# A change to a kernel

A Trainium2 kernel in raw Bass. Each change is traced through the code before it is run; then its result is given, and at the end why.

## The inputs

The reference program's inputs, by name, type and shape:

~~~text
L0_attn_x: float32 [4, 512, 128]
L0_attn_Wq: float32 [128, 128]
L0_attn_Wk: float32 [128, 128]
L0_attn_Wv: float32 [128, 128]
L0_attn_Wg: float32 [128, 128]
L0_attn_Wgk1: float32 [128, 16]
L0_attn_Wgk2: float32 [16, 128]
L0_attn_bgk2: float32 [128]
L0_attn_gamma: float32 [128]
L0_attn_beta: float32 [128]
L0_attn_Wout: float32 [128, 128]
L0_ffn_w1_w: float32 [512, 128]
L0_ffn_w1_s: float32 [512]
L0_ffn_w2_w: float32 [512, 128]
L0_ffn_w2_s: float32 [512]
L0_ffn_h1_w: float32 [512, 512]
L0_ffn_h1_s: float32 [512]
L0_ffn_h2_w: float32 [512, 512]
L0_ffn_h2_s: float32 [512]
L0_ffn_w3_w: float32 [128, 512]
L0_ffn_w3_s: float32 [128]
~~~

## The kernel

This version passes the check below. Parts that the changes do not touch are left out, as marked.

~~~python
from contextlib import ExitStack
import concourse.bass as bass
from concourse import mybir
P = 128
F32 = mybir.dt.float32
F32R = mybir.dt.float32r
ALU = mybir.AluOpType
ACT = mybir.ActivationFunctionType
EPS = 1e-5
GATE_SCALE = 1.0 / 16.0
SILU_SET, GELU_SET = "silu_and_others", "gelu_and_others"
def gla_ffn_kernel(nc, x, Wq, Wk, Wv, Wg, Wgk1, Wgk2, bgk2, gamma, beta, Wout,
                   w1_w, w1_s, w2_w, w2_s, h1_w, h1_s, h2_w, h2_s, w3_w, w3_s, out):
    B, L, HID = x.shape
    RANK = Wgk1.shape[1]
    D_HID = w1_w.shape[0]
    HEADS = 16
    DH = HID // HEADS
    TILES = L // P
    OB = D_HID // P
    assert HID == P and L == 512 and DH == 8 and OB == 4
    with ExitStack() as ctx:
        def sb(name, shape, dt=F32):
            return ctx.enter_context(nc.sbuf_tensor(name, shape, dt))
        def sem(name):
            return ctx.enter_context(nc.semaphore(name))
# ... lines 27 to 31 left out
        x_hi, x_lo, f1_hi, f1_lo, lo_abs = arena(
# ... lines 33 to 41 left out
        rep_f, y = arena(
            "place_y", 4 * ROW, ("rep_f", [P, DH, P], F32, 0), ("y", [P, 4, L], F32, 0))
        x_tok = sb("x_tok", [P, B, TILES, HID])
        proj_raw = sb("proj_raw", [P, 4, HID])
        proj_hi = sb("proj_hi", [P, 5, HID], F32R)
        proj_lo = sb("proj_lo", [P, 5, HID], F32R)
# ... lines 48 to 51 left out
        wout_beta = sb("wout_beta", [P, HID])
        VECS = 4 * OB + 4
        vec_rows = sb("vec_rows", [VECS, P])
        vec_cols = sb("vec_cols", [P, VECS])
        scales = vec_cols[:, 0:4 * OB].rearrange("p (n o) -> p n o", o=OB)
        w3_col, bgk2_col, gamma_col, beta_col = (vec_cols[:, 4 * OB + n:4 * OB + n + 1] for n in range(4))
# ... lines 58 to 61 left out
        w3_hi = sb("w3_hi", [P, OB, HID], F32R)
        w3_lo = sb("w3_lo", [P, OB, HID], F32R)
        ident = sb("ident", [P, P])
        center = sb("center", [P, P])
        rep = sb("rep", [P, DH, P], F32R)
        lo_sums = sb("lo_sums", [P, 4])
        lo_any = sb("lo_any", [P, 4])
        lo_flag = sb("lo_flag", [1, 1], mybir.dt.int32)
        ones = sb("ones", [P, 1])
        half_neg = sb("half_neg", [P, TILES])
        eps = sb("eps", [P, TILES])
        kv_tok = sb("kv_tok", [P, B, TILES, 2 * HID])
# ... lines 74 to 81 stand in the diff
        o_acc = sb("o_acc", [P, L])
        o_stats = sb("o_stats", [P, TILES, 6])
        o_mv = sb("o_mv", [P, TILES, 2])
        o_var = sb("o_var", [P, TILES])
        o_rstd = sb("o_rstd", [P, TILES])
        og = sb("og", [P, L])
# ... lines 88 to 91 left out
        x2 = sb("x2", [P, TILES, HID])
        x2_hi = sb("x2_hi", [P, L], F32R)
        x2_lo = sb("x2_lo", [P, L], F32R)
        SLOTS = 3
        full = sb("full", [P, SLOTS, L])
        e_minus = sb("e_minus", [P, TILES])
        e_shift = sb("e_shift", [P, TILES])
        yT = sb("yT", [P, L])
        e_stats = sb("e_stats", [P, TILES, 6])
        e_mv = sb("e_mv", [P, TILES, 2])
        e_var = sb("e_var", [P, TILES])
        e_rstd = sb("e_rstd", [P, TILES])
# ... lines 104 to 110 stand in the diff
        vecs_ready = sem("vecs_ready")
        wout_loaded = sem("wout_loaded")
        w12_loaded = sem("w12_loaded")
        h1_loaded = sem("h1_loaded")
# ... lines 115 to 117 left out
        consts_ready = sem("consts_ready")
        rep_ready = sem("rep_ready")
        proj_hi_ready = sem("proj_hi_ready")
        proj_lo_ready = sem("proj_lo_ready")
# ... lines 122 to 133 left out
        beta_part_ready = sem("beta_part_ready")
        beta_part_added = sem("beta_part_added")
        xT_ready = sem("xT_ready")
        x_hi_ready = sem("x_hi_ready")
        x_lo_ready = sem("x_lo_ready")
        kv_ready = sem("kv_ready")
        kv_copied = sem("kv_copied")
        z_ready = sem("z_ready")
        q_ready = sem("q_ready")
        g_ready = sem("g_ready")
        q_hi_ready = sem("q_hi_ready")
        q_lo_ready = sem("q_lo_ready")
        silu_g_ready = sem("silu_g_ready")
        z_abs_ready = sem("z_abs_ready")
        z_min_ready = sem("z_min_ready")
        z_exp_ready = sem("z_exp_ready")
        z_ln_ready = sem("z_ln_ready")
        z_log_ready = sem("z_log_ready")
        gate_ready = sem("gate_ready")
        u_ready = sem("u_ready")
# ... lines 154 to 163 left out
        o_rstd_ready = sem("o_rstd_ready")
# ... lines 165 to 167 left out
        x1_ready = sem("x1_ready")
# ... lines 169 to 199 left out
        x_rows = x.rearrange("b (j p) c -> b p j c", p=P)
        out_rows = out.rearrange("b (j p) c -> b p j c", p=P)
        def tile(j):
            return slice(j * P, (j + 1) * P)
# ... lines 204 to 214 left out
        WB = len(weight_banks)
        lo_groups = [(w12_lo[:].rearrange("p n d -> p (n d)"), 2),
                     (h_lo[:, 0].rearrange("p c d -> p (c d)"), 2 + OB),
                     (h_lo[:, 1].rearrange("p c d -> p (c d)"), 2 + 2 * OB),
                     (w3_lo[:].rearrange("p c d -> p (c d)"), WB)]
# ... lines 220 to 226 left out
        def out_bank(layer, o):
            return F[((2 * o + 1) % 4, o, (o + 2) % 4)[layer]]
        def full_block(layer, o):
            if (layer, o) not in ON_POOL:
# ... lines 231 to 242 stand in the diff
                sp.dma_start(vec_rows[n * OB:(n + 1) * OB, :],
                             v.rearrange("(o p) -> o p", p=P)).then_inc(vecs_loaded, 16)
# ... lines 245 to 251 stand in the diff
            sp.dma_start(wout[:], Wout).then_inc(wout_loaded, 16)
            sp.dma_start(h_raw[:, 0], h1_w.rearrange("(o p) c -> p o c", p=P)).then_inc(h1_loaded, 16)
            sp.dma_start(h_raw[:, 1], h2_w.rearrange("(o p) c -> p o c", p=P)).then_inc(h2_loaded, 16)
            sp.dma_start(w3_raw[:], w3_w).then_inc(w3_loaded, 16)
            def store_out(b):
                sp.wait_ge(out_ready, TILES * (b + 1) + 1)
                sp.dma_start(out_rows[b], out_tok[:, b]).then_inc(out_stored, 16)
            with sp.Fori(0, B) as b:
                store_out(b)
            sp.wait_ge(out_stored, 16 * B)
        @block.gpsimd
        def _(pool):
            nc.gpsimd.memset(ident[:], 0.0).then_inc(consts_zero, 1)
            nc.gpsimd.memset(rep_f[:], 0.0).then_inc(consts_zero, 1)
            nc.gpsimd.memset(center[:], -1.0 / P).then_inc(consts_zero, 1)
            pool.wait_ge(consts_zero, 1)
            nc.gpsimd.affine_select(out=ident[:], in_=ident[:], compare_op=ALU.not_equal, fill=1.0, base=0,
                                    pattern=[[-1, P]], channel_multiplier=1).then_inc(consts_ready, 1)
            pool.wait_ge(consts_zero, 2)
            rep_v = rep_f[:].rearrange("p k (h v) -> p k h v", v=DH)
            nc.gpsimd.affine_select(out=rep_v, in_=rep_v, compare_op=ALU.not_equal, fill=1.0, base=0,
                                    pattern=[[-1, DH], [-DH, HEADS], [0, DH]],
                                    channel_multiplier=1).then_inc(consts_ready, 1)
            nc.gpsimd.memset(half_neg[:], -0.5).then_inc(consts_ready, 1)
            nc.gpsimd.memset(eps[:], EPS).then_inc(consts_ready, 1)
            nc.gpsimd.memset(ones[:], 1.0).then_inc(consts_ready, 1)
            pool.wait_ge(consts_zero, 3)
            nc.gpsimd.affine_select(out=center[:], in_=center[:], compare_op=ALU.not_equal, fill=1.0 - 1.0 / P, base=0,
                                    pattern=[[-1, P]], channel_multiplier=1).then_inc(consts_ready, 1)
            pool.wait_ge(consts_ready, 6)
            def outer_products(b, tiles):
                for j in tiles:
                    if j == 0:
                        if not (isinstance(b, int) and b == 0):
                            pool.wait_ge(uT_ready, DH * b)
                    pool.wait_ge(kv_copied, 2 * b + j // 2 + 1)
                    k_b = kv_tok[:, b, j, 0:HID].rearrange("p (h k) -> p k h", k=DH)
                    v_b = kv_tok[:, b, j, HID:2 * HID].rearrange("p (h v) -> p h v", v=DH)
                    nc.gpsimd.tensor_tensor(
# ... lines 291 to 296 stand in the diff
                    if k == 1:
                        if not (isinstance(b, int) and b == 0):
                            pool.wait_ge(oT_ready, b)
                        first = y[:, 0]
                    else:
                        pool.wait_ge(summed, (DH - 1) * b + k - 1)
                        first = o_acc[:]
                    nc.gpsimd.tensor_tensor(o_acc[:], first, y[:, k % 4], ALU.add).then_inc(summed, 1)
# ... lines 305 to 311 left out
            def e_rstd_of(b):
# ... lines 313 to 316 left out
                nc.gpsimd.tensor_tensor(e_shift[:], e_minus[:], e_rstd[:], ALU.mult).then_inc(e_shift_ready, 1)
            def rest(b, layer, o):
# ... lines 319 to 321 left out
                nc.gpsimd.tensor_tensor(lo[:, o], full_block(layer, o), hi[:, o].bitcast(F32),
                                        ALU.subtract).then_inc(pool_rested, 1)
            def first_layer(b, f, follows):
# ... lines 325 to 327 left out
                if follows:
                    sum_over_k(b + 1, (1,))
                if f is not None:
                    e_rstd_of(f)
                if follows:
                    sum_over_k(b + 1, (2,))
            def step(a, f, follows):
                sum_over_k(a, range(3, DH))
                if follows:
                    outer_products(a + 1, (0,))
                o_rstd_of(a)
                if follows:
                    outer_products(a + 1, (1, 2))
                r_rstd_of(a)
# ... lines 342 to 349 stand in the diff
            r_rstd_of(0)
            outer_products(1, (3,))
            first_layer(0, None, True)
            with pool.Fori(0, B - 2) as i:
                step(i + 1, i, True)
            step(B - 1, B - 2, False)
            e_rstd_of(B - 1)
        @block.tensor
        def _(pe):
            def three_passes(ps, wh, wl, mh, ml, start=True, stop=True, before_lo=None):
                nc.tensor.matmul(ps, wh, mh, start=start, stop=False)
                nc.tensor.matmul(ps, wl, mh, start=False, stop=False)
# ... lines 362 to 387 stand in the diff
                    last.then_inc(kv_ready, 1)
# ... lines 389 to 404 stand in the diff
                        pe.wait_ge(q_lo_ready, 1)
                    else:
                        pe.wait_ge(x2_ready, TILES * b)
                        pe.wait_ge(e_sum_ready, b)
                elif k == 1:
                    if isinstance(b, int) and b == 0:
                        pe.wait_ge(kv_copied, 1)
                    else:
                        pe.wait_ge(x2_lo_ready, b)
                else:
                    pe.wait_ge(y_ready, DH * b + k - 1)
                nc.tensor.matmul(A[k % 2][:], rep[:, k], q_hi[:, b], start=True, stop=False)
                nc.tensor.matmul(A[k % 2][:], rep[:, k], q_lo[:, b], start=False, stop=True).then_inc(q_rep_ready, 1)
            def transpose_u(b, k):
                if k == 0:
                    pe.wait_ge(u_ready, TILES * (b + 1))
                    if not (isinstance(b, int) and b == 0):
# ... lines 422 to 428 stand in the diff
                    pe.wait_ge(scanned, DH * b + k - 1)
                for j in range(TILES):
                    last = nc.tensor.transpose(A[2 + k % 2][:, tile(j)], u_tok[:, j, k], ident[:])
                last.then_inc(uT_ready, 1)
            def transpose_o(b):
                pe.wait_ge(summed, (DH - 1) * (b + 1))
                for j in range(TILES):
                    last = nc.tensor.transpose(A[2][:, tile(j)], o_acc[:, tile(j)], ident[:])
                last.then_inc(oT_ready, 1)
            def center_o(b):
                nc.tensor.matmul(A[3][:], center[:], o_acc[:], start=True, stop=True).then_inc(centered, 1)
            def project_beta(b):
# ... lines 441 to 447 stand in the diff
                for j in range(TILES):
                    last = nc.tensor.matmul(A[0][:, tile(j)], og[:, tile(j)], wout[:], start=True, stop=True)
                last.then_inc(r_ready, 1)
            def transpose_x2(b):
                for j in range(TILES):
                    pe.wait_ge(x2_ready, TILES * b + j + 1)
                    last = nc.tensor.transpose(A[1][:, tile(j)], x2[:, j], ident[:])
                last.then_inc(x2T_ready, 1)
# ... lines 456 to 462 left out
            def ffn_in(b, o, with_lo):
# ... lines 464 to 469 left out
                for n, ready in ((0, a_ready), (1, b_ready)):
                    bank = F[(2 * o + n) % 4]
# ... lines 472 to 480 left out
            def ffn_hidden(b, layer, o, with_lo):
                src_hi = hidden[layer - 1][0]
                bank = out_bank(layer, o)
# ... lines 484 to 499 left out
            def ffn_hidden_rest(b, layer, o):
                for c in range(OB):
                    pe.wait_ge(*rested(b, layer - 1, c))
                    last = nc.tensor.matmul(out_bank(layer, o)[:], h_hi[:, layer - 1, c, tile(o)],
                                            hidden[layer - 1][1][:, c], start=False, stop=(c == OB - 1))
                last.then_inc(hid_ready, 1)
            def ffn_out(b, with_lo):
# ... lines 507 to 512 left out
                for c in range(OB):
                    pe.wait_ge(*rested(b, 2, c))
                    last = nc.tensor.matmul(W3_BANK[:], w3_hi[:, c], f1_lo[:, c], start=False, stop=(c == OB - 1))
                last.then_inc(w3_ready, 1)
            def transpose_y(b):
                pe.wait_ge(yT_ready, b + 2)
                for j in range(TILES):
                    last = nc.tensor.transpose(Y_BANK[:, tile(j)], yT[:, tile(j)], ident[:])
                last.then_inc(y_tok_ready, 1)
            def weight_bank(n):
# ... lines 523 to 529 stand in the diff
                    last = nc.tensor.transpose(F[n % 4][:, tile(j)], w, ident[:])
                last.then_inc(wT_ready, 1)
            def count_lo():
                pe.wait_ge(lo_any_ready, 1)
                pe.wait_ge(wT_lo_ready, WB)
                for n in range(len(lo_groups)):
                    last = nc.tensor.matmul(F[3][0:1, 0:1], lo_any[:, n:n + 1], ones[:], start=(n == 0),
                                            stop=(n == len(lo_groups) - 1))
                last.then_inc(lo_count_ready, 1)
# ... lines 539 to 586 left out
            def rows(with_lo):
                first_layer(0, None, with_lo, True)
                with pe.Fori(0, B - 2) as i:
                    step(i + 1, i, with_lo, True)
                step(B - 1, B - 2, with_lo, False)
                for layer in (1, 2):
                    for o in range(OB):
                        ffn_hidden(B - 1, layer, o, with_lo)
                        ffn_hidden_rest(B - 1, layer, o)
                ffn_out(B - 1, with_lo)
                transpose_y(B - 1)
            pe.wait_ge(consts_ready, 1)
# ... lines 599 to 657 stand in the diff
            pe.wait_ge(setup_done, 1)
            pe.wait_ge(lo_flag_ready, 1)
            has_lo = pe.value_load(lo_flag[0:1, 0:1], min_val=0, max_val=1)
            with pe.If(has_lo):
                rows(True)
            with pe.Else():
# ... lines 664 to 697 stand in the diff
            def keep_x2(b):
                act.wait_ge(x2_ready, TILES * (b + 1))
                nc.scalar.copy(x_tok[:, b], x2[:]).then_inc(x2_kept, 1)
            def round_x2(b):
                act.wait_ge(x2T_ready, b + 1)
                if not (isinstance(b, int) and b == 0):
                    act.wait_ge(b_ready, OB * b)
                nc.scalar.copy(x2_hi[:], A[1][:]).then_inc(x2_hi_ready, 1)
            def ffn_silu(b, o):
# ... lines 707 to 711 left out
                nc.scalar.activation(full[:, o % SLOTS], F[(2 * o) % 4][:], ACT.Silu,
                                     scale=scales[:, 0, o:o + 1]).then_inc(silu_a_ready, 1)
            def ffn_round(b, o):
                act.wait_ge(f1_ready, OB * b + o + 1)
                nc.scalar.copy(f1_hi[:, o], full_block(0, o)).then_inc(f1_hi_ready, 1)
            def ffn_gelu(b, layer, o):
# ... lines 718 to 721 left out
                bank = out_bank(layer, o)
                nc.scalar.activation(hidden[layer][0][:, o], bank[:], ACT.Gelu,
                                     scale=scales[:, 1 + layer, o:o + 1]).then_inc(gelu_hi_ready, 1)
                act.wait_ge(gelu_hi_ready, n)
                nc.scalar.activation(full_block(layer, o), bank[:], ACT.Gelu,
                                     scale=scales[:, 1 + layer, o:o + 1]).then_inc(gelu_ready, 1)
# ... lines 728 to 730 left out
            def out_normalise(b):
                act.wait_ge(e_rstd_ready, b + 1)
                act.wait_ge(e_shift_ready, b + 1)
                for j in range(TILES):
                    nc.scalar.activation(out_tok[:, b, j], out_tok[:, b, j], ACT.Identity, scale=e_rstd[:, j:j + 1],
                                         bias=e_shift[:, j:j + 1]).then_inc(out_ready, 1)
# ... lines 737 to 743 left out
            def weight_bank_hi(n):
                act.wait_ge(wT_ready, n + 1)
                nc.scalar.copy(weight_banks[n][1], F[n % 4][:]).then_inc(wT_hi_ready, 1)
            def first_layer(b, f):
# ... lines 748 to 751 left out
                nc.scalar.preload_act_table_set(GELU_SET)
# ... lines 753 to 756 left out
            def step(a, f):
# ... lines 758 to 762 left out
                round_x2(a)
                ffn_gelu(f, 2, 3)
                nc.scalar.preload_act_table_set(SILU_SET)
                scale_y(f)
# ... lines 767 to 810 stand in the diff
            first_layer(0, None)
            with act.Fori(0, B - 2) as i:
                step(i + 1, i)
            step(B - 1, B - 2)
            last_row = B - 1
            for layer in (1, 2):
                for o in range(OB):
                    ffn_gelu(last_row, layer, o)
            scale_y(last_row)
# ... lines 820 to 844 stand in the diff
                if k == 0:
                    dve.wait_ge(gate_ready, b + 1)
                if k >= 2:
                    dve.wait_ge(y_ready, DH * b + k - 1)
                elif not (isinstance(b, int) and b == 0):
                    dve.wait_ge(y_ready, DH * b)
                nc.vector.tensor_tensor_scan(state[:, k % 2], gate[:, b], A[2 + k % 2][:], 0.0,
                                             ALU.mult, ALU.add).then_inc(scanned, 1)
            def read_out(b, k):
                dve.wait_ge(q_rep_ready, DH * b + k + 1)
                dve.wait_ge(scanned, DH * b + k + 1)
                if k >= 4:
                    dve.wait_ge(summed, (DH - 1) * b + max(k - 4, 1))
                elif not (isinstance(b, int) and b == 0):
                    dve.wait_ge(summed, (DH - 1) * b)
                nc.vector.tensor_tensor(y[:, k % 4], A[k % 2][:], state[:, k % 2], ALU.mult).then_inc(y_ready, 1)
            def statistics(b, bank, stats, stats_ready, mv, mv_ready, var, var_ready):
                for j in range(TILES):
                    nc.vector.bn_stats(stats[:, j], bank[:, tile(j)]).then_inc(stats_ready, 1)
# ... lines 864 to 868 left out
                nc.vector.tensor_tensor(var[:], mv[:, :, 1], eps[:], ALU.add).then_inc(var_ready, 1)
            def normalise(dst, dst_ready, bank, mv, rstd):
                for j in range(TILES):
                    nc.vector.tensor_scalar(dst[:, j], bank[:, tile(j)], mv[:, j, 0:1], rstd[:, j:j + 1],
                                            ALU.subtract, ALU.mult).then_inc(dst_ready, 1)
            def o_statistics(b):
                dve.wait_ge(oT_ready, b + 1)
                statistics(b, A[2], o_stats, o_stats_ready, o_mv, o_mv_ready, o_var,
                           o_var_ready)
# ... lines 878 to 886 stand in the diff
                                               ALU.mult).then_inc(gated, 1)
# ... lines 888 to 893 stand in the diff
                dve.wait_ge(x1_ready, TILES * (b + 1))
                statistics(b, A[0], r_stats, r_stats_ready, r_mv, r_mv_ready, r_var,
                           r_var_ready)
            def x2_normalise(b):
                dve.wait_ge(r_rstd_ready, b + 1)
                if not (isinstance(b, int) and b == 0):
                    dve.wait_ge(x2T_ready, b)
                    dve.wait_ge(x2_kept, b)
                normalise(x2, x2_ready, A[0], r_mv, r_rstd)
            def rest_of_x2(b):
                dve.wait_ge(x2_hi_ready, b + 1)
                nc.vector.tensor_tensor(x2_lo[:], A[1][:], x2_hi[:].bitcast(F32), ALU.subtract).then_inc(x2_lo_ready, 1)
            def ffn_product(b, o):
                bank = F[(2 * o + 1) % 4]
                dve.wait_ge(b_ready, OB * b + o + 1)
                dve.wait_ge(silu_a_ready, OB * b + o + 1)
                nc.vector.scalar_tensor_tensor(full_block(0, o), bank[:], scales[:, 1, o:o + 1], full[:, o % SLOTS],
                                               ALU.mult, ALU.mult).then_inc(f1_ready, 1)
            def rest(b, layer, o):
# ... lines 913 to 919 left out
                nc.vector.tensor_tensor(lo[:, o], full_block(layer, o), hi[:, o].bitcast(F32),
                                        ALU.subtract).then_inc(dve_rested, 1)
# ... lines 922 to 938 left out
            def weight_bank_lo(n):
                dve.wait_ge(wT_hi_ready, n + 1)
                _, hi, lo, _ = weight_banks[n]
                nc.vector.tensor_tensor(lo, F[n % 4][:], hi.bitcast(F32), ALU.subtract).then_inc(wT_lo_ready, 1)
# ... lines 943 to 960 left out
            def step(a, f, follows):
# ... lines 962 to 970 left out
                read_out(a, 7)
# ... lines 972 to 974 left out
                o_statistics(a)
                apply_gate(a)
                rest(f, 2, 0)
                add_x(a)
                rest(f, 2, 1)
                x2_normalise(a)
                rest(f, 2, 2)
                rest_of_x2(a)
                if follows:
                    scan(a + 1, 0)
                rest(f, 2, 3)
                if follows:
                    scan(a + 1, 1)
# ... lines 988 to 1048 stand in the diff
            flag_lo()
            dve.sem_inc(setup_done, 1)
            dve.sem_inc(out_ready, 1)
            dve.sem_inc(e_sum_ready, 1)
            dve.sem_inc(yT_ready, 1)
            scan(1, 0)
            scan(1, 1)
            first_layer(0, None, True)
            with dve.Fori(0, B - 2) as i:
                step(i + 1, i, True)
            step(B - 1, B - 2, False)
            last_row = B - 1
# ... lines 1061 to 1083 left out
~~~

## The check

Each version is built for the chip and then run in the instruction-level simulator with its race detector on. The run must end, and the outputs must be finite and agree with the reference within bounds. A version can fail by a data race, a semaphore race, a deadlock, NaN or inf, wrong values, a read of memory that it has not written, or a refusal by the build. The simulator fills memory that was never written with NaN and refuses most reads of bytes that still belong to an earlier tile.

## Change 1, to the kernel above

~~~diff
--- before.py
+++ after.py
@@ -74,8 +74,7 @@
         q_hi = sb("q_hi", [P, B, L], F32R)
         q_lo = sb("q_lo", [P, B, L], F32R)
         silu_g = sb("silu_g", [P, B, L])
-        z_a = sb("z_a", [P, L])
-        z_log = sb("z_log", [P, L])
+        z_a = sb("z_a", [P, 2, L])
         gate = sb("gate", [P, B, L])
         u_tok = sb("u_tok", [P, TILES, DH, P])
         state = sb("state", [P, 2, L])
@@ -104,7 +103,8 @@
         A = [ctx.enter_context(nc.psum_tensor(f"att{i}", [P, L], F32)) for i in range(4)]
         F = [ctx.enter_context(nc.psum_tensor(f"ffn{i}", [P, L], F32)) for i in range(4)]
         x_loaded = [sem(f"x_loaded{b}") for b in range(B)]
-        proj_loaded = sem("proj_loaded")
+        kv_w_loaded = sem("kv_w_loaded")
+        qg_w_loaded = sem("qg_w_loaded")
         gk_loaded = sem("gk_loaded")
         vecs_loaded = sem("vecs_loaded")
         vecs_turned = sem("vecs_turned")
@@ -231,12 +231,18 @@
                 return out_bank(layer, o)[:]
             return full[:, o % SLOTS]
         W3_BANK, Y_BANK = F[2], A[0]
+        X_BANK = (A[0], F[0], F[1], F[2])
+        Z_BANK = (A[3], F[3], F[0], F[1])
+        KV_BANKS = ((A[1], A[2]), (F[3], F[2]), (F[3], F[2]), (F[3], F[2]))
+        Q_BANK = (A[0], F[0], F[0], F[0])
+        G_BANK = (F[1], F[1], F[2], F[3])
+        U_ON_DVE = (2, 3)
         block = ctx.enter_context(nc.Block())
         @block.sync
         def _(sp):
             sp.dma_start(x_tok[:, 0], x_rows[0]).then_inc(x_loaded[0], 16)
-            for n, w in enumerate((Wk, Wv, Wq, Wg)):
-                sp.dma_start(proj_raw[:, n, :], w).then_inc(proj_loaded, 16)
+            for n, w in enumerate((Wk, Wv)):
+                sp.dma_start(proj_raw[:, n, :], w).then_inc(kv_w_loaded, 16)
             sp.dma_start(wgk1[:], Wgk1).then_inc(gk_loaded, 16)
             sp.dma_start(wgk2[:], Wgk2).then_inc(gk_loaded, 16)
             for n, v in enumerate((w1_s, w2_s, h1_s, h2_s)):
@@ -245,7 +251,10 @@
             for n, v in enumerate((w3_s, bgk2, gamma, beta)):
                 sp.dma_start(vec_rows[4 * OB + n:4 * OB + n + 1, :],
                              v.rearrange("(o p) -> o p", p=P)).then_inc(vecs_loaded, 16)
-            for b in range(1, B):
+            sp.dma_start(x_tok[:, 1], x_rows[1]).then_inc(x_loaded[1], 16)
+            for n, w in enumerate((Wq, Wg)):
+                sp.dma_start(proj_raw[:, 2 + n, :], w).then_inc(qg_w_loaded, 16)
+            for b in range(2, B):
                 sp.dma_start(x_tok[:, b], x_rows[b]).then_inc(x_loaded[b], 16)
             for n, w in enumerate((w1_w, w2_w)):
                 sp.dma_start(w12_raw[:, n], w.rearrange("(o p) c -> p o c", p=P)).then_inc(w12_loaded, 16)
@@ -291,6 +300,10 @@
                         u_tok[:, j].rearrange("p k (h v) -> p k h v", v=DH),
                         v_b.unsqueeze(1).to_broadcast([P, DH, HEADS, DH]),
                         k_b.unsqueeze(3).to_broadcast([P, DH, HEADS, DH]), ALU.mult).then_inc(u_ready, 1)
+            def log_gate(b):
+                pool.wait_ge(z_min_ready, b + 1)
+                pool.wait_ge(z_ln_ready, b + 1)
+                nc.gpsimd.tensor_tensor(gate[:, b], gate[:, b], z_a[:, b % 2], ALU.subtract).then_inc(z_log_ready, 1)
             def sum_over_k(b, ks):
                 for k in ks:
                     pool.wait_ge(y_ready, DH * b + k + 1)
@@ -342,8 +355,14 @@
                 if follows:
                     outer_products(a + 1, (3,))
                 first_layer(a, f, follows)
-            outer_products(0, range(TILES))
-            sum_over_k(0, range(1, DH))
+            outer_products(0, [j for j in range(TILES) if j not in U_ON_DVE])
+            log_gate(0)
+            log_gate(1)
+            sum_over_k(0, (1,))
+            log_gate(2)
+            sum_over_k(0, (2, 3))
+            log_gate(3)
+            sum_over_k(0, range(4, DH))
             outer_products(1, (0,))
             o_rstd_of(0)
             outer_products(1, (1, 2))
@@ -362,26 +381,26 @@
                 if before_lo is not None:
                     pe.wait_ge(*before_lo)
                 return nc.tensor.matmul(ps, wh, ml, start=False, stop=stop)
-            def front_banks(b):
-                return A if b == 0 else F
             def transpose_x(b):
                 pe.wait_ge(x_loaded[b], 16)
-                if b >= 2:
-                    pe.wait_ge(q_lo_ready, b)
-                for j in range(TILES):
-                    last = nc.tensor.transpose(front_banks(b)[0][:, tile(j)], x_tok[:, b, j, :], ident[:])
+                for j in range(TILES):
+                    last = nc.tensor.transpose(X_BANK[b][:, tile(j)], x_tok[:, b, j, :], ident[:])
                 last.then_inc(xT_ready, 1)
             def project_kv(b):
-                pe.wait_ge(x_hi_ready, b + 1)
-                pe.wait_ge(x_lo_ready, b + 1)
+                if b == 0:
+                    pe.wait_ge(x_hi_ready, 1)
+                    pe.wait_ge(x_lo_ready, 1)
+                    pe.wait_ge(proj_lo_ready, 1)
                 kv_h = proj_hi[:, 0:2, :].rearrange("p n c -> p (n c)")
                 kv_l = proj_lo[:, 0:2, :].rearrange("p n c -> p (n c)")
                 for pair in range(2):
-                    if b >= 2:
+                    if b == 1:
+                        pe.wait_ge(*((z_min_ready, 2), (x_lo_ready, 4))[pair])
+                    elif b >= 2:
                         pe.wait_ge(kv_copied, 2 * (b - 1) + pair + 1)
                     for half in range(2):
                         t = tile(2 * pair + half)
-                        ps = front_banks(b)[1 + pair][:, half * 2 * HID:(half + 1) * 2 * HID]
+                        ps = KV_BANKS[b][pair][:, half * 2 * HID:(half + 1) * 2 * HID]
                         nc.tensor.matmul(ps, x_hi[:, b, t], kv_h, start=True, stop=False)
                         nc.tensor.matmul(ps, x_hi[:, b, t], kv_l, start=False, stop=False)
                         last = nc.tensor.matmul(ps, x_lo[:, b, t], kv_h, start=False, stop=True)
@@ -389,16 +408,19 @@
             def project(b, n, bank, ready):
                 three_passes(bank[:], proj_hi[:, n], proj_lo[:, n], x_hi[:, b], x_lo[:, b]).then_inc(ready, 1)
             def project_z(b):
-                if b == 0:
-                    pe.wait_ge(proj_lo_ready, 2)
-                if b >= 2:
-                    pe.wait_ge(z_log_ready, b)
-                project(b, 4, front_banks(b)[3], z_ready)
+                pe.wait_ge(proj_lo_ready, 2)
+                pe.wait_ge(x_lo_ready, b + 1)
+                project(b, 4, Z_BANK[b], z_ready)
             def project_q(b):
-                project(b, 2, front_banks(b)[0], q_ready)
+                pe.wait_ge(proj_lo_ready, 3)
+                if b == 1:
+                    pe.wait_ge(z_min_ready, 3)
+                elif b >= 2:
+                    pe.wait_ge(q_lo_ready, b)
+                project(b, 2, Q_BANK[b], q_ready)
             def project_g(b):
-                pe.wait_ge(*((q_lo_ready, B), (kv_copied, 2 * B - 1), (kv_copied, 2 * B), (z_log_ready, B))[b])
-                project(b, 3, F[b], g_ready)
+                pe.wait_ge(*((z_min_ready, 4), (beta_part_added, 1), (kv_copied, 2 * B), (kv_copied, 2 * B - 1))[b])
+                project(b, 3, G_BANK[b], g_ready)
             def replicate_q(b, k):
                 if k == 0:
                     if isinstance(b, int) and b == 0:
@@ -422,7 +444,7 @@
                         pe.wait_ge(o_stats_ready, TILES * b)
                 elif k == 1:
                     if isinstance(b, int) and b == 0:
-                        pe.wait_ge(z_log_ready, 1)
+                        pe.wait_ge(z_min_ready, 1)
                     else:
                         pe.wait_ge(gated, b)
                 else:
@@ -441,7 +463,7 @@
                 pe.wait_ge(silu_g_ready, b + 1)
                 pe.wait_ge(wout_beta_ready, 1)
                 for j in range(TILES):
-                    last = nc.tensor.matmul(F[b][:, tile(j)], silu_g[:, b, tile(j)], wout_beta[:], start=True, stop=True)
+                    last = nc.tensor.matmul(G_BANK[b][:, tile(j)], silu_g[:, b, tile(j)], wout_beta[:], start=True, stop=True)
                 last.then_inc(beta_part_ready, 1)
             def project_out(b):
                 pe.wait_ge(gated, b + 1)
@@ -523,7 +545,7 @@
                 blocks, _, _, loaded = weight_banks[n]
                 pe.wait_ge(*loaded)
                 if n < 4:
-                    pe.wait_ge(beta_part_added, n + 1)
+                    pe.wait_ge(*((q_lo_ready, B), (beta_part_added, 2), (beta_part_added, 3), (beta_part_added, 4))[n])
                 else:
                     pe.wait_ge(wT_lo_ready, n - 3)
                 for j, w in enumerate(blocks):
@@ -599,59 +621,51 @@
             transpose_x(0)
             pe.wait_ge(gk_loaded, 32)
             nc.tensor.transpose(A[3][0:RANK, 0:P], wgk1[:], ident[:]).then_inc(gk1T_ready, 1)
-            pe.wait_ge(vecs_loaded, 16 * 8)
-            nc.tensor.transpose(A[1][:, 0:VECS], vec_rows[:], ident[0:VECS, 0:VECS]).then_inc(vecs_turned, 1)
+            project_kv(0)
             pe.wait_ge(gk1T_copied, 1)
             nc.tensor.matmul(A[3][:, P:2 * P], wgk1T[:], wgk2[:], start=True, stop=True).then_inc(gk12_ready, 1)
-            pe.wait_ge(vecs_ready, 1)
-            pe.wait_ge(proj_lo_ready, 1)
-            project_kv(0)
-            project_q(0)
+            pe.wait_ge(vecs_loaded, 16 * 8)
+            nc.tensor.transpose(F[3][:, 0:VECS], vec_rows[:], ident[0:VECS, 0:VECS]).then_inc(vecs_turned, 1)
             project_z(0)
             transpose_x(1)
+            pe.wait_ge(vecs_ready, 1)
+            project_q(0)
+            project_z(1)
+            transpose_x(2)
+            transpose_u(0, 0)
+            transpose_u(0, 1)
             pe.wait_ge(rep_ready, 1)
             replicate_q(0, 0)
             replicate_q(0, 1)
-            project_kv(1)
-            project_z(1)
-            project_q(1)
-            transpose_u(0, 0)
-            transpose_u(0, 1)
-            transpose_x(2)
-            project_kv(2)
             project_z(2)
-            project_q(2)
-            for k in (2, 3):
+            transpose_x(3)
+            for k in range(2, DH):
                 transpose_u(0, k)
                 replicate_q(0, k)
-            transpose_x(3)
-            project_kv(3)
-            project_z(3)
-            project_q(3)
-            for k in (4, 5, 6):
-                transpose_u(0, k)
-                replicate_q(0, k)
-            for b in range(B):
-                project_g(b)
-            transpose_u(0, 7)
-            replicate_q(0, 7)
-            for b in range(B):
-                project_beta(b)
-            weight_bank(0)
-            weight_bank(1)
+                if k == 3:
+                    project_z(3)
+                elif k == 4:
+                    project_kv(1)
+                elif k == 5:
+                    project_q(1)
+                elif k == 6:
+                    project_g(0)
+            project_kv(2)
             transpose_o(0)
             center_o(0)
-            weight_bank(2)
-            weight_bank(3)
-            weight_bank(4)
+            project_beta(0)
+            project_q(2)
             project_out(0)
-            weight_bank(5)
-            weight_bank(6)
-            weight_bank(7)
+            project_kv(3)
+            project_q(3)
+            for b in range(1, B):
+                project_g(b)
+            weight_bank(0)
+            for b in range(1, B):
+                project_beta(b)
             transpose_x2(0)
-            weight_bank(8)
-            weight_bank(9)
-            weight_bank(10)
+            for n in range(1, WB):
+                weight_bank(n)
             count_lo()
             transpose_u(1, 0)
             transpose_u(1, 1)
@@ -664,34 +678,33 @@
                 rows(False)
         @block.scalar
         def _(act):
-            def front_banks(b):
-                return A if b == 0 else F
             def round_x(b):
                 act.wait_ge(xT_ready, b + 1)
-                nc.scalar.copy(x_hi[:, b], front_banks(b)[0][:]).then_inc(x_hi_ready, 1)
+                nc.scalar.copy(x_hi[:, b], X_BANK[b][:]).then_inc(x_hi_ready, 1)
             def copy_kv(b):
                 for pair in range(2):
                     act.wait_ge(kv_ready, 2 * b + pair + 1)
                     nc.scalar.copy(kv_tok[:, b, 2 * pair:2 * pair + 2, :].rearrange("p j c -> p (j c)"),
-                                   front_banks(b)[1 + pair][:]).then_inc(kv_copied, 1)
+                                   KV_BANKS[b][pair][:]).then_inc(kv_copied, 1)
             def round_q(b):
                 act.wait_ge(q_ready, b + 1)
-                nc.scalar.copy(q_hi[:, b], front_banks(b)[0][:]).then_inc(q_hi_ready, 1)
+                nc.scalar.copy(q_hi[:, b], Q_BANK[b][:]).then_inc(q_hi_ready, 1)
             def log_part(b):
                 act.wait_ge(z_ready, b + 1)
-                if b >= 1:
-                    act.wait_ge(z_log_ready, b)
-                nc.scalar.activation(z_a[:], front_banks(b)[3][:], ACT.Abs, bias=bgk2_col).then_inc(z_abs_ready, 1)
+                if b >= 2:
+                    act.wait_ge(z_log_ready, b - 1)
+                z = z_a[:, b % 2]
+                nc.scalar.activation(z, Z_BANK[b][:], ACT.Abs, bias=bgk2_col).then_inc(z_abs_ready, 1)
                 act.wait_ge(z_abs_ready, b + 1)
-                nc.scalar.activation(z_a[:], z_a[:], ACT.Exp, scale=-1.0).then_inc(z_exp_ready, 1)
+                nc.scalar.activation(z, z, ACT.Exp, scale=-1.0).then_inc(z_exp_ready, 1)
                 act.wait_ge(z_exp_ready, b + 1)
-                nc.scalar.activation(z_a[:], z_a[:], ACT.Ln, bias=1.0).then_inc(z_ln_ready, 1)
+                nc.scalar.activation(z, z, ACT.Ln, bias=1.0).then_inc(z_ln_ready, 1)
             def gates(b):
                 act.wait_ge(z_log_ready, b + 1)
-                nc.scalar.activation(gate[:, b], z_log[:], ACT.Exp, scale=GATE_SCALE).then_inc(gate_ready, 1)
+                nc.scalar.activation(gate[:, b], gate[:, b], ACT.Exp, scale=GATE_SCALE).then_inc(gate_ready, 1)
             def silu_of_g(b):
                 act.wait_ge(g_ready, b + 1)
-                nc.scalar.activation(silu_g[:, b], F[b][:], ACT.Silu).then_inc(silu_g_ready, 1)
+                nc.scalar.activation(silu_g[:, b], G_BANK[b][:], ACT.Silu).then_inc(silu_g_ready, 1)
             def fold_beta():
                 act.wait_ge(wout_loaded, 16)
                 nc.scalar.activation(wout_beta[:], wout[:], ACT.Identity, scale=beta_col).then_inc(wout_beta_ready, 1)
@@ -767,44 +780,47 @@
                 first_layer(a, f)
             nc.scalar.preload_act_table_set("natural_log_exp_and_others")
             round_x(0)
-            act.wait_ge(proj_loaded, 64)
-            nc.scalar.copy(proj_hi[:, 0:4], proj_raw[:]).then_inc(proj_hi_ready, 1)
+            act.wait_ge(kv_w_loaded, 32)
+            nc.scalar.copy(proj_hi[:, 0:2], proj_raw[:, 0:2]).then_inc(proj_hi_ready, 1)
             act.wait_ge(gk1T_ready, 1)
             nc.scalar.copy(wgk1T[:], A[3][0:RANK, 0:P]).then_inc(gk1T_copied, 1)
-            act.wait_ge(vecs_turned, 1)
-            nc.scalar.copy(vec_cols[:], A[1][:, 0:VECS]).then_inc(vecs_ready, 1)
+            act.wait_ge(consts_ready, 2)
+            nc.scalar.copy(rep[:], rep_f[:]).then_inc(rep_ready, 1)
+            copy_kv(0)
             act.wait_ge(gk12_ready, 1)
             nc.scalar.copy(proj_hi[:, 4], A[3][:, P:2 * P]).then_inc(proj_hi_ready, 1)
-            copy_kv(0)
-            round_q(0)
+            act.wait_ge(vecs_turned, 1)
+            nc.scalar.copy(vec_cols[:], F[3][:, 0:VECS]).then_inc(vecs_ready, 1)
             act.wait_ge(vecs_ready, 1)
             log_part(0)
+            act.wait_ge(qg_w_loaded, 32)
+            nc.scalar.copy(proj_hi[:, 2:4], proj_raw[:, 2:4]).then_inc(proj_hi_ready, 1)
             round_x(1)
-            act.wait_ge(consts_ready, 2)
-            nc.scalar.copy(rep[:], rep_f[:]).then_inc(rep_ready, 1)
             gates(0)
+            round_q(0)
+            log_part(1)
+            round_x(2)
+            gates(1)
+            log_part(2)
+            round_x(3)
+            gates(2)
+            log_part(3)
+            copy_kv(1)
+            gates(3)
+            nc.scalar.preload_act_table_set(SILU_SET)
+            fold_beta()
+            round_q(1)
+            silu_of_g(0)
+            copy_kv(2)
+            round_q(2)
+            copy_kv(3)
+            round_q(3)
             for b in range(1, B):
-                copy_kv(b)
-                log_part(b)
-                round_q(b)
-                gates(b)
-                if b + 1 < B:
-                    round_x(b + 1)
-            fold_beta()
-            for b in range(B):
                 silu_of_g(b)
             weight_bank_hi(0)
-            weight_bank_hi(1)
-            weight_bank_hi(2)
-            weight_bank_hi(3)
-            weight_bank_hi(4)
-            weight_bank_hi(5)
-            weight_bank_hi(6)
-            weight_bank_hi(7)
             round_x2(0)
-            weight_bank_hi(8)
-            weight_bank_hi(9)
-            weight_bank_hi(10)
+            for n in range(1, WB):
+                weight_bank_hi(n)
             act.wait_ge(g_ready, B)
             for n in range(len(lo_groups)):
                 sum_lo(n)
@@ -820,25 +836,25 @@
             out_normalise(last_row)
         @block.vector
         def _(dve):
-            def front_banks(b):
-                return A if b == 0 else F
             def rest_of_x(b):
                 dve.wait_ge(x_hi_ready, b + 1)
-                nc.vector.tensor_tensor(x_lo[:, b], front_banks(b)[0][:], x_hi[:, b].bitcast(F32),
+                nc.vector.tensor_tensor(x_lo[:, b], X_BANK[b][:], x_hi[:, b].bitcast(F32),
                                         ALU.subtract).then_inc(x_lo_ready, 1)
+            def outer_product(j):
+                dve.wait_ge(kv_copied, j // 2 + 1)
+                k_b = kv_tok[:, 0, j, 0:HID].rearrange("p (h k) -> p k h", k=DH)
+                v_b = kv_tok[:, 0, j, HID:2 * HID].rearrange("p (h v) -> p h v", v=DH)
+                nc.vector.tensor_tensor(
+                    u_tok[:, j].rearrange("p k (h v) -> p k h v", v=DH),
+                    v_b.unsqueeze(1).to_broadcast([P, DH, HEADS, DH]),
+                    k_b.unsqueeze(3).to_broadcast([P, DH, HEADS, DH]), ALU.mult).then_inc(u_ready, 1)
             def min_z(b):
-                bank = front_banks(b)[3]
                 dve.wait_ge(z_abs_ready, b + 1)
-                nc.vector.tensor_scalar(bank[:], bank[:], bgk2_col, 0.0, ALU.add, ALU.min).then_inc(z_min_ready, 1)
-            def log_gate(b):
-                dve.wait_ge(z_min_ready, b + 1)
-                dve.wait_ge(z_ln_ready, b + 1)
-                if b >= 1:
-                    dve.wait_ge(gate_ready, b)
-                nc.vector.tensor_tensor(z_log[:], front_banks(b)[3][:], z_a[:], ALU.subtract).then_inc(z_log_ready, 1)
+                nc.vector.tensor_scalar(gate[:, b], Z_BANK[b][:], bgk2_col, 0.0, ALU.add,
+                                        ALU.min).then_inc(z_min_ready, 1)
             def rest_of_q(b):
                 dve.wait_ge(q_hi_ready, b + 1)
-                nc.vector.tensor_tensor(q_lo[:, b], front_banks(b)[0][:], q_hi[:, b].bitcast(F32),
+                nc.vector.tensor_tensor(q_lo[:, b], Q_BANK[b][:], q_hi[:, b].bitcast(F32),
                                         ALU.subtract).then_inc(q_lo_ready, 1)
             def scan(b, k):
                 dve.wait_ge(uT_ready, DH * b + k + 1)
@@ -878,9 +894,11 @@
             def add_beta_part(b):
                 dve.wait_ge(beta_part_ready, b + 1)
                 row = x_tok[:, b].rearrange("p j c -> p (j c)")
-                nc.vector.tensor_tensor(row, F[b][:], row, ALU.add).then_inc(beta_part_added, 1)
+                nc.vector.tensor_tensor(row, G_BANK[b][:], row, ALU.add).then_inc(beta_part_added, 1)
             def apply_gate(b):
                 dve.wait_ge(centered, b + 1)
+                if isinstance(b, int) and b == 0:
+                    dve.wait_ge(silu_g_ready, 1)
                 if not (isinstance(b, int) and b == 0):
                     dve.wait_ge(r_ready, b)
                 nc.vector.scalar_tensor_tensor(og[:], A[3][:], gamma_col, silu_g[:, b], ALU.mult,
@@ -888,6 +906,8 @@
             def add_x(b):
                 dve.wait_ge(r_ready, b + 1)
                 dve.wait_ge(o_rstd_ready, b + 1)
+                if isinstance(b, int) and b == 0:
+                    dve.wait_ge(beta_part_added, 1)
                 for j in range(TILES):
                     nc.vector.scalar_tensor_tensor(A[0][:, tile(j)], A[0][:, tile(j)], o_rstd[:, j:j + 1],
                                                    x_tok[:, b, j], ALU.mult, ALU.add).then_inc(x1_ready, 1)
@@ -988,61 +1008,55 @@
                 first_layer(a, f, follows)
             rest_of_x(0)
             dve.wait_ge(proj_hi_ready, 1)
-            nc.vector.tensor_tensor(proj_lo[:, 0:4], proj_raw[:], proj_hi[:, 0:4].bitcast(F32),
+            nc.vector.tensor_tensor(proj_lo[:, 0:2], proj_raw[:, 0:2], proj_hi[:, 0:2].bitcast(F32),
                                     ALU.subtract).then_inc(proj_lo_ready, 1)
             dve.wait_ge(proj_hi_ready, 2)
             nc.vector.tensor_tensor(proj_lo[:, 4], A[3][:, P:2 * P], proj_hi[:, 4].bitcast(F32),
                                     ALU.subtract).then_inc(proj_lo_ready, 1)
-            rest_of_q(0)
+            outer_product(U_ON_DVE[0])
             dve.wait_ge(vecs_ready, 1)
             min_z(0)
+            outer_product(U_ON_DVE[1])
+            dve.wait_ge(proj_hi_ready, 3)
+            nc.vector.tensor_tensor(proj_lo[:, 2:4], proj_raw[:, 2:4], proj_hi[:, 2:4].bitcast(F32),
+                                    ALU.subtract).then_inc(proj_lo_ready, 1)
             rest_of_x(1)
-            log_gate(0)
+            rest_of_q(0)
+            scan(0, 0)
             min_z(1)
-            rest_of_q(1)
-            log_gate(1)
-            scan(0, 0)
-            rest_of_x(2)
             scan(0, 1)
             read_out(0, 0)
+            rest_of_x(2)
+            read_out(0, 1)
+            scan(0, 2)
             min_z(2)
+            read_out(0, 2)
+            scan(0, 3)
+            rest_of_x(3)
+            read_out(0, 3)
+            scan(0, 4)
+            min_z(3)
+            read_out(0, 4)
+            scan(0, 5)
+            read_out(0, 5)
+            scan(0, 6)
+            rest_of_q(1)
+            read_out(0, 6)
+            scan(0, 7)
+            read_out(0, 7)
+            o_statistics(0)
+            apply_gate(0)
+            add_beta_part(0)
             rest_of_q(2)
-            scan(0, 2)
-            read_out(0, 1)
-            log_gate(2)
-            rest_of_x(3)
-            scan(0, 3)
-            read_out(0, 2)
-            min_z(3)
+            add_x(0)
             rest_of_q(3)
-            scan(0, 4)
-            read_out(0, 3)
-            log_gate(3)
-            scan(0, 5)
-            read_out(0, 4)
-            scan(0, 6)
-            read_out(0, 5)
-            scan(0, 7)
-            read_out(0, 6)
-            read_out(0, 7)
-            for b in range(B):
+            x2_normalise(0)
+            weight_bank_lo(0)
+            for b in range(1, B):
                 add_beta_part(b)
-            weight_bank_lo(0)
-            weight_bank_lo(1)
-            o_statistics(0)
-            weight_bank_lo(2)
-            weight_bank_lo(3)
-            apply_gate(0)
-            weight_bank_lo(4)
-            add_x(0)
-            weight_bank_lo(5)
-            weight_bank_lo(6)
-            x2_normalise(0)
-            weight_bank_lo(7)
             rest_of_x2(0)
-            weight_bank_lo(8)
-            weight_bank_lo(9)
-            weight_bank_lo(10)
+            for n in range(1, WB):
+                weight_bank_lo(n)
             dve.wait_ge(wT_lo_ready, WB)
             dve.wait_ge(lo_summed, len(lo_groups))
             nc.vector.tensor_scalar(lo_any[:], lo_sums[:], 0.0, 1.0, ALU.not_equal, ALU.mult).then_inc(lo_any_ready, 1)
~~~

### Trace

1. Hunks in order.
- `z_a` becomes `[P, 2, L]` and `z_log` goes, so SBUF size is unchanged.
- `proj_loaded` splits into `kv_w_loaded` and `qg_w_loaded`.
- Bank tables X, Z, KV, Q, G and `U_ON_DVE` appear.
- SP loads Wk, Wv first, then x row 1, Wq, Wg.
- Pool gains `log_gate`; its row 0 outer products keep j = 0, 1.
- PE: banks and waits of transpose_x, kv, z, q, g, `transpose_u` k=1, beta and weight banks change; the prologue is reordered.
- ACT: the same banks, in-place gates, new order.
- DVE: `outer_product`, `min_z` into `gate`, two extra row 0 waits, new order.

2. Loads. `kv_w_loaded` gets two DMAs of 16 and ACT waits 32, the full count. `qg_w_loaded` is the same. `proj_hi_ready` steps 1, 2, 3 mean columns 0:2, 4, 2:4. DVE writes `proj_lo` in that order after waits 1, 2, 3. kv waits `proj_lo_ready` 1, z waits 2, q waits 3, and g follows q on PE. Each operand is written first.

3. A banks early. The wgk1 transpose fills A[3] rows 0:RANK. The gk12 matmul waits `gk1T_copied`. ACT reads it, DVE reads after `proj_hi_ready` 2, and `project_z(0)` waits `proj_lo_ready` 2: no overlap. `project_kv(0)` writes A[1], A[2], which nothing used before. `project_q(0)` takes A[0], whose readers ended by `x_lo_ready` 1, waited in `project_kv(0)`.

4. F[3]. The vector transpose lands there and ACT copies it. Could `project_z(1)` overwrite it early? PE passes `pe.wait_ge(vecs_ready, 1)` first. Then kv(1) pair 0 waits `z_min_ready` 2, after both Abs and min of Z row 1. kv(2) waits `kv_copied` 3, kv(3) waits 5, g(3) waits 7. Each names the last reader.

5. F[0]: x(1), then z(2) with `x_lo_ready` 3 (at least 2), q(1) with `z_min_ready` 3, q(2) with `q_lo_ready` 2, q(3) with 3, and weight bank 0 with 4. F[1]: x(2), z(3) with `x_lo_ready` 4, g(0) with `z_min_ready` 4, beta(0) after silu 1, g(1) after `beta_part_added` 1, and weight bank 1 after 2. F[2]: x(3), kv(1) pair 1 with `x_lo_ready` 4, kv(2) 4, kv(3) 6, g(2) with `kv_copied` 8, and weight bank 2 after added 3. Weight bank 3 on F[3] waits added 4. ACT and DVE reads of one bank are serialised by hi-then-lo and abs-then-min waits.

6. Row 0 attention. `transpose_u(0, 0)` writes A[2]. Is the kv pair 1 copy done? It waits `u_ready` 4; DVE tiles 2 and 3 wait `kv_copied` 2, so yes. `transpose_u(0, 1)` on A[3] waits `z_min_ready` 1, the last reader now that `log_gate` reads SBUF. A[1] waits `kv_copied` 1, and A[0] waits `q_lo_ready` 1.

7. `u_ready` now has two incrementing engines. Could a wait of 4 be met by a different mix? Pool's row 1 tile 0 waits `uT_ready` 8, which follows PE's wait for 4. Exactly 2 + 2 meet it. The `uT_ready` wait also covers Pool overwriting DVE's `u_tok` tiles.

8. DVE outer product legality: both inputs and the output are SBUF, starting at partition 0, with three free dims: v steps (0, 8, 1), k steps (1, 8, 0). The Trainium skill's page on DVE scalar operands gives this instruction three 3-D patterns, so the shape fits if partitions are counted apart, as the Pool form of the same operation has it.

9. Gate chain. DVE writes `gate[:, b]` from PSUM; Pool waits `z_min_ready` and `z_ln_ready` b+1, and all its operands are SBUF, which meets the PSUM page's rule against GpSimd in PSUM. ACT waits `z_log_ready` b+1, and scan waits `gate_ready`. z_a slot: rows 2 and 3 wait `z_log_ready` 1 and 2, the Pool reads of rows 0 and 1. The Abs, Exp and Ln steps keep their own waits. `y` over `rep_f`: the first y write follows `q_rep_ready`, behind `rep_ready`.

10. Deadlock, first stretch. ACT `gates(0)` needs Pool log 0, which needs kv copies and `min_z(0)`, all earlier. DVE `rest_of_q(0)` needs `project_q(0)`, which needs `proj_lo_ready` 3, earlier on DVE. `scan(0, 0)` needs `uT_ready` 1, and PE gets there after z(1), needing `x_lo_ready` 2, also earlier. `rest_of_x(2)` follows `read_out(0, 0)`, and PE has issued that replicate before waiting `x_lo_ready` 3.

11. Middle. `min_z(2)` needs `z_ready` 3 and ACT past `gates(1)`, Pool log 1: available. Pool log 2 stands behind `y_ready` 2, given by `read_out(0, 1)` before `min_z(2)`. `rest_of_x(3)` precedes z(3) and needs only `uT_ready` 4 and `q_rep_ready` 3, issued by k = 3. `min_z(3)` follows `scan(0, 4)`, whose transpose comes after z(3) on PE. Pool log 3 follows the sum at k = 3, `y_ready` 4, produced before. `read_out(0, 6)` wants `summed` 2, before log 3. `rest_of_q(1)` needs ACT through `gates(3)` and `project_q(1)`, issued at k = 5 while `uT_ready` 7 comes at k = 6. No cycle.

12. Last stretch. `transpose_o(0)` needs `summed` 7. PE's `project_beta(0)` needs silu 1 and `wout_beta_ready`, both on ACT before `copy_kv(2)`. `project_q(2)` needs `q_lo_ready` 2, done. `project_out(0)` needs `gated` 1, from `apply_gate(0)`, which waits silu 1. kv(3) needs `kv_copied` 6 by ACT, no later PE work. `project_q(3)` needs `q_lo_ready` 3, placed before `add_x(0)`; `add_x(0)` needs `r_ready` 1, earlier on PE, and Pool's `o_rstd_of`, behind only `kv_copied` 3. `x2_normalise(0)` needs `r_rstd_of(0)`, behind `kv_copied` 4. `weight_bank_lo(0)` needs ACT past silu 3, hence g(1) with added 1, done. Then added 2 to 4 follow, and x2's transpose precedes bank 1 on PE, `round_x2(0)` and `rest_of_x2(0)` likewise. No cycle.

13. Lost coverage. `add_x(0)` reads x_tok just changed on DVE: it waits `beta_part_added` 1. For later rows, DVE's wait for `wT_lo_ready` WB lies behind PE's wait for added 4. wout for `project_out(0)` is covered by `wout_beta_ready` in `project_beta(0)`. `lo_abs` shares an arena with `x_hi`: ACT waits `g_ready` B, and g(3) is the last projection to read x_hi; PE matmuls complete in order. ACT table sets: Silu comes after the preload, with Exp and Ln before it. The arenas in the omitted lines cannot be checked.

14. Weighing: no fault was found. The riskiest new access is Pool's in-place update of `gate[:, b]` between DVE and ACT, closed by `pool.wait_ge(z_min_ready, b + 1)` and `act.wait_ge(z_log_ready, b + 1)`; the next is the A[2] overwrite, closed by `u_ready` 4. The forecast is a pass, with residual doubt on unseen arena lines.

Verdict before the run: it passes the check (chance of passing: 88 in 100).

### Result

The version passed the check.

## Why change 1 passed

A near version failed with a data race:

~~~text
RaceCondition: Single-core race (core 0)
READ(x_tok) without proper synchronization with prior op WRITE(x_tok) which is DVE instruction #42, but this READ is only synchronized with DVE instructions through #41.
Prior Instruction I-3057 : DVE TensorTensor wait:S[beta_part_ready]>=1 out=[dt.float32@x_tok_set:[[2048, 128], [1, 512]]] in=[dt.float32@ffn1_set:[[512, 128], [1, 512]], dt.float32@x_tok_set:[[2048, 128], [1, 512]]] op=AluOpType.add  update:S[beta_part_added]++1
[cut]
~~~

From that version to this one:

~~~diff
--- before.py
+++ after.py
@@ -907,4 +907,6 @@
                 dve.wait_ge(r_ready, b + 1)
                 dve.wait_ge(o_rstd_ready, b + 1)
+                if isinstance(b, int) and b == 0:
+                    dve.wait_ge(beta_part_added, 1)
                 for j in range(TILES):
                     nc.vector.scalar_tensor_tensor(A[0][:, tile(j)], A[0][:, tile(j)], o_rstd[:, j:j + 1],
~~~

The easiest place to break is row 0 of `x_tok`. `add_beta_part(0)` rewrites it on DVE, and `add_x(0)` reads it on DVE with only `rest_of_q(2)` between them.

Before the change, all `add_beta_part` calls stood ahead of `weight_bank_lo(0)`. The lo copy of bank 0 lay behind PE's `pe.wait_ge(beta_part_added, n + 1)`, so DVE had waited on that write before `add_x(0)`. Now `weight_bank_lo(0)` comes after `add_x(0)`. The wait on `r_ready` reaches back through `project_out(0)` to `gated`, which `apply_gate(0)` increments before `add_beta_part(0)` runs. PE's first wait on `beta_part_added` is in `project_g(1)`, after `project_out(0)`.

Without `dve.wait_ge(beta_part_added, 1)`, the near version's message names the write, DVE #42, waiting `beta_part_ready` and adding from `ffn1`, which is `G_BANK[0]`. It says the read is covered only through #41, likely `apply_gate(0)`. The reader is likely `add_x(0)`, since the message does not name it. The added lines supply the wait.

The rule comes from the message and the Trainium skill's VectorE page: program order on DVE does not make a same-engine read-after-write safe. That page also says one intervening DVE op removes the stale read it measured, and `rest_of_q(2)` is one, so harm of the near version on a chip is unclear and not run.

The trace in hindsight. The forecast was right. Step 13 decided it: "it waits `beta_part_added` 1" is the line whose absence raced.

Step 11 is false in "needs only `uT_ready` 4 and `q_rep_ready` 3": `rest_of_x(3)` also waits `x_hi_ready` 4, from ACT's `round_x(3)` behind `log_part(2)` and so `z_ready` 3. PE issues `project_z(2)` earlier, so no cycle results.

Step 12 is false in "behind only `kv_copied` 3": Pool's `o_rstd_of(0)` also follows `pool.wait_ge(uT_ready, DH * b)`, 8 for row 1, and sums up to `y_ready` 8, all produced earlier.

Step 8 leaned partly on the Pool form of the operation; the build accepted the DVE form. The pass settles step 13's doubt about unseen arenas for the simulator only.

To carry over. When a reordering moves a same-engine reader ahead of work whose semaphore chain used to cover an earlier write on that engine, trace whether any remaining wait covers that engine's instructions through that write; DVE queue order does not count.
